# State-space scan, causal attention and gated experts over sixteen sequences

A Trainium2 kernel in raw Bass, and a series of changes to it. Each change is traced through the code, then its result is given.

Each engine runs its own queue of a prologue, one body per sequence (a hardware loop for sequences 2 to 13) and, where it needs one, a tail. In body i the engines work on the attention and scan of sequence i, the output, gating and experts of sequence i - 1, the final norm of sequence i - 2, and the projections and first norms of i + 1 and i + 2. Per head, the Tensor engine computes `scores`, the Vector engine takes `maxima`, the Scalar engine runs `exps`, the Vector and GpSimd engines split the result into fp16 halves, `turn_p` transposes them, `copy_pt` moves them into `PT` and `weigh` multiplies by V. Small buffers such as `mx`, `P32`, `Ph` and `PT` are indexed by head modulo 2 or 3. Order between engines, and most order between dependent instructions of one engine, comes from counting semaphores, whose targets are mostly computed from the sequence, head and step.

## The inputs

The reference program's inputs, by name, type and shape:

~~~text
L0_attn_x: float32 [16, 256, 128]
L0_attn_a_log: float32 [128, 16]
L0_attn_b: float32 [128, 16]
L0_attn_c: float32 [128, 16]
L0_attn_dt_w: float32 [128, 128]
L0_attn_dt_b: float32 [128]
L0_attn_conv_w: float32 [128, 1, 3]
L0_attn_conv_b: float32 [128]
L0_ffn_ln_g: float32 [128]
L0_ffn_ln_b: float32 [128]
L0_ffn_Wq: float32 [128, 1024]
L0_ffn_Wk: float32 [128, 1024]
L0_ffn_Wv: float32 [128, 1024]
L0_ffn_q_scale: float32 [16, 1, 64]
L0_ffn_k_scale: float32 [16, 1, 64]
L0_ffn_Wo: float32 [1024, 128]
L0_ffn_gate_w: float32 [128, 8]
L0_ffn_gate_b: float32 [8]
L0_ffn_w1: float32 [8, 128, 512]
L0_ffn_b1: float32 [8, 512]
L0_ffn_w2: float32 [8, 512, 128]
L0_ffn_b2: float32 [8, 128]
~~~

## The kernel

This version passes the check below. Parts that the changes do not touch are left out, as marked.

~~~python
from contextlib import ExitStack
import numpy as np
import concourse.bass as bass
from concourse import mybir
from concourse.alu_op_type import AluOpType as ALU
F32 = mybir.dt.float32
F16 = mybir.dt.float16
BF16 = mybir.dt.bfloat16
ACT = mybir.ActivationFunctionType
AX = mybir.AxisListType
NSEQ, SEQ, D = 16, 256, 128
P = 128
T = SEQ // P
H, DH = 16, 64
HD = H * DH
NE, FF = 8, 512
FC = FF // P
DS = 16
PT_ACT = (2, 6, 9, 12)
GH = 4
NG = H // GH
PC = SEQ + P
NJ = 4 * T
NT = 5 * T
WS = 64.0
LN_EPS, L2_EPS = 1e-5, 1e-12
QK_SCALE = 10.0
DT_MIN, DT_MAX = 0.001, 0.1
MASKED = -1e9
LAST = NSEQ - 1
KG, KGA = 24, 4
KN = 4
KO, KOA = 22, 4
KE = 12
KC = 5
def build(nc, x, a_log, b, c, dt_w, dt_b, conv_w, conv_b, ln_g, ln_b, Wq, Wk, Wv, q_scale, k_scale,
          Wo, gate_w, gate_b, w1, b1, w2, b2, out):
    ctx = ExitStack()
    with ctx:
        def sb(name, shape, dt=F32):
            return ctx.enter_context(nc.sbuf_tensor(name, shape, dt))
        def sem(name):
            return ctx.enter_context(nc.semaphore(name))
        ident = sb("ident", [P, P])
        ident16 = sb("ident16", [P, P], F16)
        identb = sb("identb", [P, P], BF16)
        mask = sb("mask", [P, P])
        maskb = sb("maskb", [P, P], BF16)
        wh = sb("wh", [P, 3 * HD], F16)
        wl = sb("wl", [P, 3 * HD], F16)
        w1h = sb("w1h", [P, NE * FF], F16)
        w1l = sb("w1l", [P, NE * FF], F16)
        w2s = sb("w2s", [P, NE * FC, D])
        wos = sb("wos", [P, HD // P, D])
        crow = sb("crow", [P, HD])
        dtw = sb("dtw", [P, D])
        dtwT = sb("dtwT", [P, D])
        b1r = sb("b1r", [NE * FC, P])
        b1c = sb("b1c", [P, NE * FC])
        cols = sb("cols", [P, 8])
        lng, lnb, dtb, cb = (cols[:, n:n + 1] for n in range(4))
        half_dtb = sb("half_dtb", [P, 1])
        grow = sb("grow", [P, D])
        brow = sb("brow", [P, D])
        gbrow = sb("gbrow", [P, NE])
        gws = sb("gws", [P, NE])
        b2s = sb("b2s", [NE, D])
        al = sb("al", [P, DS])
        bs = sb("bs", [P, DS])
        cs = sb("cs", [P, DS])
        bc = sb("bc", [P, DS])
# ... lines 72 to 103 left out
        QT = sb("QT", [P, H, SEQ], F16)
        KT = sb("KT", [P, H, SEQ], F16)
        KL = sb("KL", [P, H // 2, SEQ], F16)
# ... lines 107 to 112 left out
        PT = sb("PT", [P, 2, 2, 3, P], F16)
# ... lines 114 to 116 left out
        OT = sb("OT", [P, HD // P, SEQ])
# ... lines 118 to 164 left out
        bank = [ctx.enter_context(nc.psum_tensor(f"bank{n}", [P, 512], F32)) for n in range(8)]
# ... lines 166 to 180 left out
        S = {n: sem(n) for n in names}
# ... lines 182 to 192 left out
        def tiles(ap):
            return ap.rearrange("(t p) d -> p t d", p=P)
# ... lines 195 to 200 left out
        def bodies(eng, prologue, body, tail):
            prologue()
            body(0, older=False, old=False, new=True, newer=True)
            body(1, older=False, old=True, new=True, newer=True)
            with eng.Fori(2, NSEQ - 2) as i:
                body(i, older=True, old=True, new=True, newer=True)
            body(NSEQ - 2, older=True, old=True, new=True, newer=False)
            body(LAST, older=True, old=True, new=False, newer=False)
            tail()
        def from_one(eng, semaphore, value):
            if not isinstance(value, int) or value > 0:
                eng.wait_ge(semaphore, value)
        def pt_copied(s, h):
            on_act = sum(n in PT_ACT for n in range(h + 1))
            if h in PT_ACT:
                return pt_act, s * len(PT_ACT) + on_act
            return pt_dve, s * (H - len(PT_ACT)) + h + 1 - on_act
        def square_on(eng, ops, s, j):
            eng.wait_ge(qk_raw, s * NJ + j + 1)
            from_one(eng, qk_sum, s * NJ + j - 1)
            ops.tensor_tensor(sq[:, j % 2, :], raw[:, j, :], raw[:, j, :], ALU.mult).then_inc(qk_sq, 1)
# ... lines 222 to 236 left out
        def _(sp):
            def load_x(s):
                if not isinstance(s, int) or s > 0:
                    sp.wait_ge(g_vec, (s - 1) * KG + 10)
                sp.dma_start(xin[:, :, :], tiles(x[s])).then_inc(x_loaded, 16)
# ... lines 242 to 245 left out
            def store_out(s):
                sp.wait_ge(e_vec, (s + 1) * KE)
                sp.dma_start(tiles(out[s]), fin[:, :, :]).then_inc(fin_free, 16)
# ... lines 249 to 254 left out
            def prologue():
# ... lines 256 to 272 left out
                load_w1(0)
            def body(i, older, old, new, newer):
                if newer:
                    load_x(i + 2)
                if not old:
                    load_w1(1)
                if old:
                    load_xres(i)
                if older:
                    store_out(i - 2)
            def tail():
# ... lines 284 to 288 left out
        def _(pe):
# ... lines 290 to 317 left out
            def turn_qk(s, n):
# ... lines 319 to 337 left out
                last.then_inc(t_ready, 1)
            def scores(s, h, before):
                if h == 0:
                    pe.wait_ge(t_done, (s + 1) * NT)
                if h < 2 and before:
                    pe.wait_ge(gelu_done, (s - 1) * NE * FC - 2 * (1 - h))
                if h >= 2:
                    pe.wait_ge(ex_done, s * 2 * H + 2 * (h - 1))
                o, p0 = score_b[h % 2], DH * (h % 2)
                for t in range(T):
                    keys = (t + 1) * P
                    dst = o[:, t * P:t * P + keys]
                    q = QT[:, h, t * P:(t + 1) * P]
                    mm(dst, q, KT[:, h, 0:keys], start=True, stop=False)
                    mm(dst, q[p0:p0 + DH, :], KL[p0:p0 + DH, h // 2, 0:keys], start=False, stop=False)
                    last = mm(dst[:, t * P:keys], identb[:, :], maskb[:, :], start=False, stop=True)
                last.then_inc(sc_ready, 1)
# ... lines 355 to 362 left out
            def weigh(s, h, before):
                g = h // GH
                pe.wait_ge(*pt_copied(s, h))
                if h == 0:
                    pe.wait_ge(v_lo, (s + 1) * 2 * T)
                    if before:
                        pe.wait_ge(acc_done, (s - 1) * NE * T)
                if h == GH:
                    if not isinstance(s, int) or s > 0:
                        pe.wait_ge(o_vec, (s - 1) * KO + 11)
                if h % GH == 0 and g >= 2:
                    pe.wait_ge(ot_done, s * NG + g - 1)
                for t in range(T):
                    dst = sum_b[g % 2][:, (t * GH + h % GH) * DH:(t * GH + h % GH + 1) * DH]
                    terms = [(a, kb) for kb in range(t + 1) for a in ((0, Vh), (0, Vl), (1, Vh))]
                    for n, ((half, v), kb) in enumerate(terms):
                        last = mm(dst, PT[:, h % 2, half, t + kb, :], v[:, kb, h * DH:(h + 1) * DH],
                                  start=(n == 0), stop=(n == len(terms) - 1))
                last.then_inc(pv_done, 1)
# ... lines 382 to 405 left out
                        last = tr(sum_b[1][:, t * P:(t + 1) * P], z2[:, t, :], ident[:, :])
                    last.then_inc(o_tr, 1)
                elif part == 3:
                    pe.wait_ge(o_vec, s * KO + 11)
                    for t in range(T):
                        last = mm(o0[:, t * NE:(t + 1) * NE], h2T[:, t * P:(t + 1) * P], gws[:, :],
                                  start=True, stop=True)
                    last.then_inc(o_gate, 1)
                elif part == 4:
                    pe.wait_ge(o_vec, s * KO + 20)
                    for t in range(T):
                        last = tr(o1[:, t * P:(t + 1) * P], gate[:, t, :], ident[:, :])
                    last.then_inc(o_gT, 1)
                else:
                    pe.wait_ge(o_vec, s * KO + 21)
                    for t in range(T):
                        last = mm(o0[:, t * P:(t + 1) * P], gateT[0:NE, t * P:(t + 1) * P], b2s[:, :],
                                  start=True, stop=True)
                    last.then_inc(o_b2, 1)
            def expert_up(s, e):
                if e == 0:
                    pe.wait_ge(o_vec, s * KO + 13)
                for q in (2 * e, 2 * e + 1):
                    if q >= 2:
                        pe.wait_ge(gelu_done, s * NE * FC + 2 * (q - 1))
                    for m in range(2):
                        f = (2 * q + m) * P
                        dst = score_b[q % 2][:, m * SEQ:(m + 1) * SEQ]
                        mm(dst, w1h[:, f:f + P], h2h[:, :], start=True, stop=False)
                        mm(dst, w1h[:, f:f + P], h2l[:, :], start=False, stop=False)
                        last = mm(dst, w1l[:, f:f + P], h2h[:, :], start=False, stop=True)
                    last.then_inc(w1_ready, 1)
            def expert_down(s, e):
                pe.wait_ge(gelu_done, s * NE * FC + FC * (e + 1))
                if e >= 2:
                    pe.wait_ge(acc_done, s * NE * T + T * (e - 1))
                for t in range(T):
                    for m in range(FC):
                        last = mm(sum_b[e % 2][:, t * P:(t + 1) * P], hid[:, e % 2, m, t * P:(t + 1) * P],
                                  w2s[:, e * FC + m, :], start=(m == 0), stop=(m == FC - 1))
                    last.then_inc(w2_ready, 1)
            def step_sizes(s):
                pe.wait_ge(c_vec, s * KC + 3)
                pe.wait_ge(v_lo, (s + 1) * 2 * T)
                mm(misc_b[1][:, 0:SEQ], dtwT[:, :], xf[:, :], start=True, stop=True).then_inc(dt_ready, 1)
            def turn_y(s):
                pe.wait_ge(y_done, (s + 1) * DS)
                pe.wait_ge(wo_copied, s + 1)
                for t in range(T):
                    last = tr(sum_b[1][:, t * P:(t + 1) * P], y[:, t * P:(t + 1) * P], ident[:, :])
                last.then_inc(y_tr, 1)
            def heads(i, k, old, older):
                if 2 <= k < H:
                    scores(i, k, older)
                if 5 <= k < H + 5:
                    weigh(i, k - 5, older)
                if 3 <= k < H + 3:
                    turn_p(i, k - 3)
                if k in (10, 14, 18):
                    turn_o(i, (k - 10) // GH)
                if k == 21:
                    turn_o(i, NG - 1)
            def prologue():
                pe.wait_ge(const_vec, 3)
                turn(0)
                pe.wait_ge(d_cols, 16 * 7)
                tr(misc_b[1][:, 0:D], dtw[:, :], ident[:, :])
                tr(misc_b[1][:, D:D + NE * FC], b1r[:, :], ident[0:NE * FC, 0:NE * FC]).then_inc(setup_tr, 1)
                pe.wait_ge(w_low, 1)
                pe.wait_ge(setup_vec, 1)
                for j in range(NJ):
                    project(0, j)
                for n in range(4):
                    turn_qk(0, n)
                pe.wait_ge(w_low, 2)
                for j in range(2 * T):
                    project_v(0, j)
                for n in range(4, NT):
                    turn_qk(0, n)
                pe.wait_ge(v_lo, 2 * T)
                turn(1)
                step_sizes(0)
                scores(0, 0, False)
                scores(0, 1, False)
                pe.wait_ge(d_w2, 16)
                pe.wait_ge(d_wo, 16)
            def body(i, older, old, new, newer):
                for k in range(H + 1):
                    heads(i, k, old, older)
                    if old and k in (1, 2):
                        output(i - 1, k - 1, older)
                    if old and k == 4:
                        turn_y(i - 1)
                    if old and k == 7:
                        output(i - 1, 2)
                    if new and 2 <= k < 2 + NJ:
                        if k == 3:
                            pe.wait_ge(tanh_done, i + 1)
                        project(i + 1, k - 2)
                    if old and k == 10:
                        if new:
                            pe.wait_ge(qk_raw, (i + 2) * NJ - 1)
                        output(i - 1, 3)
                    if old and k == 14:
                        if new:
# ... lines 511 to 521 left out
                for m in range(NE + 2):
                    for k in (H + 1 + 2 * m, H + 2 + 2 * m):
                        heads(i, k, old, older)
                        if old and k % 2 == 1 and m < NE:
                            expert_up(i - 1, m)
                    if new and m in (NE - 1, NE):
                        scores(i + 1, m - NE + 1, old)
                    if not old and m == NE + 1:
                        pe.wait_ge(w1_low, 2)
# ... lines 531 to 560 left out
        def _(act):
            fn = nc.scalar.activation
            def with_exp_and_ln():
                nc.scalar.preload_act_table_set("natural_log_exp_and_others")
            def with_gelu_and_tanh():
                nc.scalar.preload_act_table_set("gelu_apprx_tanh_and_others")
# ... lines 567 to 570 left out
            def norm(s, n):
                act.wait_ge(g_vec, s * KG + (4, 14)[n])
                inverse_root(g_act, s * KGA + 2 * n, gmv[:, :, 1], gln[:, :], gy[:, :], eps_ln[:, :])
            def copy_raw(s, j):
                act.wait_ge(qk_ready, s * NJ + j + 1)
                fn(raw[:, j, :], misc_b[j % 2][:, :], ACT.Copy).then_inc(qk_raw, 1)
            def norm_qk(s):
                act.wait_ge(qk_sum, (s + 1) * NJ)
                inverse_root(n_act, s * 2, ssq[:, :], nln[:, :], ny[:, :], eps_l2[:, :])
# ... lines 580 to 590 left out
            def split_w1(half):
                act.wait_ge(d_w1, 16 * (half + 1))
                fn(w1h[:, half * W1COLS:(half + 1) * W1COLS], W132, ACT.Copy, scale=WS).then_inc(w1_high, 1)
            def root_o(s):
                act.wait_ge(o_vec, s * KO + 4)
                inverse_root(o_act, s * KOA, omv[:, :, 1], oln[:, :], oy[:, :], eps_ln[:, :])
            def copy_output(s):
                act.wait_ge(wo_ready, s + 1)
                fn(z2[:, :, :].rearrange("p t d -> p (t d)"), sum_b[1][:, 0:SEQ], ACT.Copy).then_inc(wo_copied, 1)
            def gate_exps(s):
                act.wait_ge(o_vec, s * KO + 17)
                for t in range(T):
                    fn(ge[:, t, :], gl[:, t, :], ACT.Exp, accum_out=gs[:, t:t + 1]).then_inc(o_act, 1)
# ... lines 604 to 642 left out
            def last_norm(s):
                act.wait_ge(e_vec, s * KE + 4)
                inverse_root(e_act, s * 2, emv[:, :, 1], eln[:, :], ey[:, :], eps_ln[:, :])
            def prologue():
                for n, src in enumerate((ln_g, ln_b, dt_b, conv_b)):
                    act.dma_start(cols[:, n:n + 1], src.unsqueeze(1)).then_inc(d_cols, 16)
                act.dma_start(cols[:, 4:7], conv_w.rearrange("p a k -> p (a k)")).then_inc(d_cols, 16)
                act.dma_start(dtw[:, :], dt_w).then_inc(d_cols, 16)
                act.dma_start(b1r[:, :], b1.rearrange("e (c p) -> (e c) p", p=P)).then_inc(d_cols, 16)
                with_exp_and_ln()
                act.wait_ge(const_vec, 3)
                norm(0, 0)
                act.wait_ge(d_w, 48)
                fn(wh[:, 0:2 * HD], W32[:, 0:2 * HD], ACT.Copy, scale=WS).then_inc(w_high, 1)
                norm(0, 1)
                fn(wh[:, 2 * HD:3 * HD], W32[:, 2 * HD:3 * HD], ACT.Copy, scale=WS).then_inc(w_high, 1)
                act.wait_ge(d_small, 16 * 10)
                fn(spt[:, 0, :], al[:, :], ACT.Abs).then_inc(setup_act, 1)
                act.wait_ge(setup_act, 1)
                fn(spt[:, 1, :], spt[:, 0, :], ACT.Exp, scale=-1.0).then_inc(setup_act, 1)
                act.wait_ge(setup_act, 2)
                fn(spt[:, 2, :], spt[:, 1, :], ACT.Ln, bias=1.0).then_inc(setup_act, 1)
                act.wait_ge(w_low, 2)
                for j in range(NJ):
                    copy_raw(0, j)
                norm_qk(0)
                for n in range(4):
                    copy_turned(0, n)
                for j in range(2 * T):
                    v_high(0, j)
                for n in range(4, NT):
                    copy_turned(0, n)
                norm(1, 0)
                norm(1, 1)
                act.wait_ge(setup_vec, 4)
                with_gelu_and_tanh()
                step_tanh(0)
                with_exp_and_ln()
            def heads(i, k):
                if k - 4 in PT_ACT:
                    copy_pt(i, k - 4)
                if k in (11, 15, 19):
                    copy_ot(i, (k - 11) // GH)
                if k == 21:
                    copy_ot(i, NG - 1)
            def body(i, older, old, new, newer):
                for k in range(H + 1):
                    if k >= 1:
                        exps(i, k - 1)
                        decay(i, k - 1)
                    if new and 3 <= k < 3 + NJ:
                        copy_raw(i + 1, k - 3)
                    heads(i, k)
                    if old and k == 3:
                        copy_output(i - 1)
                    if older and k == 1:
                        last_norm(i - 2)
                    if newer and k == 3:
                        norm(i + 2, 0)
                    if old and k == 4:
                        root_o(i - 1)
                    if newer and k == 10:
                        norm(i + 2, 1)
                    if old and k == 12:
                        gate_exps(i - 1)
                    if new and k == 12:
                        norm_qk(i + 1)
                with_gelu_and_tanh()
                for m in range(NE + 2):
                    if not old and m in (2, 6):
                        split_w1(m // 4)
                    if new and m in (2, 4):
                        v_high(i + 1, m - 2)
                        v_high(i + 1, m - 1)
                    if new and 3 <= m < 8:
                        copy_turned(i + 1, 2 * m - 6)
                        copy_turned(i + 1, 2 * m - 5)
                    for k in (H + 1 + 2 * m, H + 2 + 2 * m):
                        heads(i, k)
                    if old and m < NE:
                        gelus(i - 1, m)
                    if new and m == 7:
                        step_tanh(i + 1)
                with_exp_and_ln()
            def tail():
                last_norm(LAST - 1)
                copy_output(LAST)
                root_o(LAST)
                gate_exps(LAST)
                with_gelu_and_tanh()
                for e in range(NE):
                    gelus(LAST, e)
                with_exp_and_ln()
                last_norm(LAST)
            bodies(act, prologue, body, tail)
        @block.gpsimd
        def _(pool):
            def square(s, j):
                square_on(pool, nc.gpsimd, s, j)
            def q_scaled(s, n):
                t, w = divmod(n, 2)
                pool.wait_ge(qk_sq, s * NJ + 4 * t + w + 1)
                nc.gpsimd.tensor_tensor(raw[:, 4 * t + w, :], raw[:, 4 * t + w, :],
                                        crow[:, w * 512:(w + 1) * 512], ALU.mult).then_inc(qc_done, 1)
            def q_low(s, n):
                t, w = divmod(n, 2)
                pool.wait_ge(q_hi, s * 2 * T + n + 1)
                pair = Qs[:, t, 4 * w:4 * w + 4, :, :]
                src = raw[:, 4 * t + w, :].rearrange("p (a h d) -> p a h d", h=2, d=DH)
                nc.gpsimd.tensor_tensor(pair[:, :, 1:3, :], src, pair[:, :, 0:4:3, :], ALU.subtract
                                        ).then_inc(q_lo, 1)
            def q_unit(s, n):
                pool.wait_ge(qc_done, s * 2 * T + n + 1)
                over_norm_on(pool, nc.gpsimd, s, n, 0, q_norm)
            def k_unit(s, n):
                over_norm_on(pool, nc.gpsimd, s, n, 1, k_norm)
            def k_low(s, n):
                k_low_on(pool, nc.gpsimd, s, n)
            def p_low(s, h):
                pool.wait_ge(p_hi, s * H + h + 1)
                nc.gpsimd.tensor_tensor(Pl[:, h % 2, :], P32[:, h % 3, :], Ph[:, h % 2, :], ALU.subtract
                                        ).then_inc(p_lo, 1)
            def x_bias(s):
                pool.wait_ge(xres_loaded, 16 * (s + 1))
                from_one(pool, xy_done, s)
                nc.gpsimd.tensor_tensor(xb[:, :, :], xres[:, :, :],
                                        brow[:, :].unsqueeze(1).broadcast_to([P, T, D]), ALU.add
                                        ).then_inc(xb_done, 1)
            def prologue():
                nc.gpsimd.memset(ident[:, :], 0.0).then_inc(const_pool, 1)
                nc.gpsimd.memset(mask[:, :], 0.0).then_inc(const_pool, 1)
                pool.wait_ge(const_pool, 2)
                nc.gpsimd.affine_select(out=ident[:, :], in_=ident[:, :], compare_op=ALU.not_equal, fill=1.0,
                                        base=0, pattern=[[-1, P]], channel_multiplier=1
                                        ).then_inc(const_pool, 1)
                nc.gpsimd.affine_select(out=mask[:, :], in_=mask[:, :], compare_op=ALU.is_ge, fill=MASKED,
                                        base=0, pattern=[[-1, P]], channel_multiplier=1
                                        ).then_inc(const_pool, 1)
                pool.wait_ge(d_small, 16 * 10)
                pool.wait_ge(setup_vec, 2)
                for n in range(2 * T):
                    q_scaled(0, n)
                for n in range(2 * T):
                    q_unit(0, n)
                for n in range(2 * T):
                    q_low(0, n)
            def body(i, older, old, new, newer):
                for k in range(H + 2):
                    if old and k == 0:
                        x_bias(i - 1)
                    if new and 4 <= k < 4 + NJ:
                        square(i + 1, k - 4)
                    if 2 <= k:
                        p_low(i, k - 2)
                if new:
                    for n in range(2 * T):
                        k_unit(i + 1, n)
                    for n in range(2 * T):
                        q_scaled(i + 1, n)
                        q_unit(i + 1, n)
                        if n % 2 == 1:
                            q_low(i + 1, n - 1)
                            q_low(i + 1, n)
                    for n in range(2 * T):
                        k_low(i + 1, n)
            def tail():
                x_bias(LAST)
            bodies(pool, prologue, body, tail)
        @block.vector
        def _(dve):
            V = nc.vector
            def root_step(n, semaphore, done, root_ready, ve, y0, a, b_, dst, src, eps):
                if n == 0:
                    dve.wait_ge(semaphore, done)
                    V.tensor_scalar(ve, src, eps, None, ALU.add).then_inc(semaphore, 1)
                    dve.wait_ge(*root_ready)
                    dve.wait_ge(semaphore, done + 1)
                    V.scalar_tensor_tensor(a, y0, -0.5, ve, ALU.mult, ALU.mult).then_inc(semaphore, 1)
                elif n == 1:
                    dve.wait_ge(semaphore, done + 2)
                    V.tensor_tensor(b_, a, y0, ALU.mult).then_inc(semaphore, 1)
                else:
                    dve.wait_ge(semaphore, done + 3)
                    V.scalar_tensor_tensor(dst, b_, 1.5, y0, ALU.add, ALU.mult).then_inc(semaphore, 1)
            def stats(semaphore, src, st6):
                for t in range(T):
                    V.bn_stats(st6[:, t, :], src(t)).then_inc(semaphore, 1)
            def aggregate(semaphore, done, st6, mv):
                dve.wait_ge(semaphore, done)
                V.memset(pad[:, :], 0.0)
                for t in range(T):
                    V.bn_aggr(mv[:, t, :], st6[:, t, :]).then_inc(semaphore, 1)
            def normalise(semaphore, done, dst, src, mv, r):
                dve.wait_ge(semaphore, done)
                for t in range(T):
                    V.tensor_scalar(dst[:, t, :], src(t), mv[:, t, 0:1], r[:, t:t + 1],
                                    ALU.subtract, ALU.mult).then_inc(semaphore, 1)
            def g_step(s, n):
                at = s * KG
                if n < 12:
                    src = (lambda t: xin[:, t, :]) if n < 6 else (lambda t: xn[:, t, :])
                    at += 10 * (n // 6)
                if n in (0, 6):
                    if n == 0:
                        dve.wait_ge(x_loaded, 16 * (s + 1))
                    else:
                        dve.wait_ge(g_vec, at)
                    stats(g_vec, src, gst)
                elif n in (1, 7):
                    aggregate(g_vec, at + 2, gst, gmv)
                elif n in (2, 3, 4, 8, 9, 10):
                    root_step(n % 6 - 2, g_vec, at + 4, (g_act, s * KGA + 2 + 2 * (n // 6)), gve[:, :],
                              gy[:, :], gu[:, :], gw[:, :], gr[:, :], gmv[:, :, 1], LN_EPS)
                elif n in (5, 11):
                    normalise(g_vec, at + 8, (xn, z)[n // 6], src, gmv, gr)
                elif n == 12:
                    dve.wait_ge(g_tr, s + 1)
                    V.tensor_copy(xnT[:, 1:SEQ + 1], misc_b[0][:, 0:SEQ]).then_inc(g_vec, 1)
                    V.tensor_scalar(hT[:, :], misc_b[0][:, SEQ:2 * SEQ], lng, lnb, ALU.mult, ALU.add
                                    ).then_inc(g_vec, 1)
                elif n == 13:
                    dve.wait_ge(g_vec, at + 22)
                    V.tensor_copy(hTh[:, :], hT[:, :]).then_inc(g_vec, 1)
                else:
                    dve.wait_ge(g_vec, at + 23)
                    V.tensor_tensor(hTl[:, :], hT[:, :], hTh[:, :], ALU.subtract).then_inc(g_vec, 1)
# ... lines 869 to 877 left out
            def norm_step(s, n):
                if n == 0:
                    dve.wait_ge(qk_sum, (s + 1) * NJ)
                from_zero = s * KN
                if n == 0:
                    V.tensor_scalar(nve[:, :], ssq[:, :], L2_EPS * WS * WS, None, ALU.add).then_inc(n_vec, 1)
                    dve.wait_ge(n_act, s * 2 + 2)
                    dve.wait_ge(n_vec, from_zero + 1)
                    V.scalar_tensor_tensor(nu[:, :], ny[:, :], -0.5, nve[:, :], ALU.mult, ALU.mult
                                           ).then_inc(n_vec, 1)
                elif n == 1:
                    dve.wait_ge(n_vec, from_zero + 2)
                    V.tensor_tensor(nw[:, :], nu[:, :], ny[:, :], ALU.mult).then_inc(n_vec, 1)
                else:
                    dve.wait_ge(n_vec, from_zero + 3)
                    V.scalar_tensor_tensor(nr[:, :], nw[:, :], 1.5, ny[:, :], ALU.add, ALU.mult
                                           ).then_inc(n_vec, 1)
# ... lines 895 to 900 left out
            def v_low(s, j):
                t, w = divmod(j, 2)
                dve.wait_ge(v_hi, s * 2 * T + j + 1)
                V.scalar_tensor_tensor(Vl[:, t, w * 512:(w + 1) * 512], misc_b[j % 2][:, :], 1.0 / WS,
                                       Vh[:, t, w * 512:(w + 1) * 512], ALU.mult, ALU.subtract
                                       ).then_inc(v_lo, 1)
            def maxima(s, h):
                dve.wait_ge(sc_ready, s * H + h + 1)
                for t in range(T):
                    V.tensor_reduce(mx[:, h % 2, t:t + 1], score_b[h % 2][:, t * P:t * P + (t + 1) * P], AX.X,
                                    ALU.max, negate=True).then_inc(mx_done, 1)
            def p_high(s, h):
                dve.wait_ge(ex_done, s * 2 * H + 2 * h + 2)
                from_one(dve, pt_ready, s * H + h - 1)
                V.tensor_copy(Ph[:, h % 2, :], P32[:, h % 3, :]).then_inc(p_hi, 1)
# ... lines 916 to 920 left out
            def inverse_sums(s, g):
                dve.wait_ge(ex_done, s * 2 * H + 2 * GH * (g + 1))
                V.reciprocal(rr[:, g % 2, :], rs[:, g, :, :].rearrange("p t h -> p (t h)")).then_inc(rr_done, 1)
# ... lines 924 to 982 left out
            def add_expert(s, e, t):
                if t == 0:
                    dve.wait_ge(w2_ready, s * NE * T + (e + 1) * T)
                if e > 0:
                    dve.wait_ge(acc_done, s * NE * T + (e - 1) * T + t + 1)
                elif t == 0:
                    dve.wait_ge(o_vec, (s + 1) * KO)
                V.scalar_tensor_tensor(acc[:, t, :], sum_b[e % 2][:, t * P:(t + 1) * P],
                                       gate[:, t, e:e + 1], acc[:, t, :], ALU.mult, ALU.add
                                       ).then_inc(acc_done, 1)
# ... lines 993 to 1001 left out
            def step_inputs(s, n):
                if n == 0:
                    dve.wait_ge(tanh_done, s + 1)
                    half = 0.5 * (DT_MAX - DT_MIN)
                    V.tensor_scalar(dt[:, :], th[:, :], half, half + DT_MIN, ALU.mult, ALU.add
                                    ).then_inc(c_vec, 1)
                else:
                    dve.wait_ge(c_vec, s * KC + 4)
                    V.tensor_tensor(u[:, :], dt[:, :], xf[:, :], ALU.mult).then_inc(c_vec, 1)
# ... lines 1011 to 1053 left out
            def prologue():
                V.memset(pad[:, :], 0.0).then_inc(fin_free, 16)
                V.memset(eps_ln[:, :], LN_EPS)
                V.memset(eps_l2[:, :], L2_EPS * WS * WS)
                V.memset(xnT[:, :], 0.0)
                V.memset(gate[:, :, :].rearrange("p t e -> p (t e)"), 0.0)
                dve.wait_ge(const_pool, 4)
                V.tensor_copy(ident16[:, :], ident[:, :]).then_inc(const_vec, 1)
                V.tensor_copy(identb[:, :], ident[:, :]).then_inc(const_vec, 1)
                V.tensor_copy(maskb[:, :], mask[:, :]).then_inc(const_vec, 1)
                for n in range(12):
                    g_step(0, n)
                for n, (c0, c1) in enumerate(((0, 2 * HD), (2 * HD, 3 * HD))):
                    dve.wait_ge(w_high, n + 1)
                    V.scalar_tensor_tensor(wl[:, c0:c1], W32[:, c0:c1], WS, wh[:, c0:c1],
                                           ALU.mult, ALU.subtract).then_inc(w_low, 1)
                    if n == 0:
                        dve.wait_ge(d_cols, 16 * 7)
                        for part in range(12, 15):
                            g_step(0, part)
                        dve.wait_ge(setup_tr, 1)
                        V.tensor_copy(dtwT[:, :], misc_b[1][:, 0:D])
                        V.tensor_copy(b1c[:, :], misc_b[1][:, D:D + NE * FC]).then_inc(setup_vec, 1)
                V.tensor_scalar(half_dtb[:, :], dtb, 0.5, None, ALU.mult)
                dve.wait_ge(d_small, 16 * 10)
                V.tensor_tensor(bc[:, :], bs[:, :], cs[:, :], ALU.mult)
                V.scalar_tensor_tensor(crow[:, :], crow[:, :], QK_SCALE, krow, ALU.mult, ALU.mult
                                       ).then_inc(setup_vec, 1)
                dve.wait_ge(setup_vec, 2)
                for j in range(NJ):
                    square_on(dve, V, 0, j)
                    qk_sums(0, j)
                    if j < 3:
                        convolve(0, j)
                dve.wait_ge(setup_act, 3)
                V.scalar_tensor_tensor(spt[:, 3, :], al[:, :], 0.0, spt[:, 2, :], ALU.max, ALU.add
                                       ).then_inc(setup_vec, 1)
                dve.wait_ge(setup_vec, 3)
                V.tensor_scalar(negA[:, :], spt[:, 3, :], -1.0, None, ALU.mult).then_inc(setup_vec, 1)
                for n in range(3):
                    norm_step(0, n)
                for n in range(2 * T):
                    over_norm_on(dve, V, 0, n, 1, k_norm)
                    k_high(0, n)
                for n in range(2 * T):
                    q_high(0, n)
                for j in range(2 * T):
                    v_low(0, j)
                for n in range(2 * T):
                    k_low_on(dve, V, 0, n)
                for n in range(15):
                    g_step(1, n)
                maxima(0, 0)
                step_inputs(0, 0)
                step_inputs(0, 1)
            def split_w1(half):
                dve.wait_ge(w1_high, half + 1)
                V.scalar_tensor_tensor(w1l[:, half * W1COLS:(half + 1) * W1COLS], W132, WS,
                                       w1h[:, half * W1COLS:(half + 1) * W1COLS], ALU.mult, ALU.subtract
                                       ).then_inc(w1_low, 1)
            E_AT = {(1, 0): 0, (1, 2): 1, (3, 0): 2, (3, 1): 3, (3, 2): 4, (4, 0): 5, (5, 0): 6, (5, 2): 7}
            G_AT = {(2, 0): 0, (2, 2): 1, (7, 1): 2, (7, 2): 3, (8, 1): 4, (9, 0): 5, (9, 1): 6, (9, 2): 7,
                    (12, 0): 8, (12, 1): 9, (12, 2): 10}
            O_AT = {(4, 1): 0, (4, 2): 1, (6, 0): 2, (6, 1): 3, (6, 2): 4, (7, 0): 5, (8, 0): 6, (8, 2): 7,
                    (10, 0): 8, (11, 0): 9, (11, 1): 10, (11, 2): 11, (13, 0): 12, (13, 2): 13, (15, 0): 14,
                    (16, 1): 15}
            N_AT = {(14, 0): 0, (14, 1): 1, (14, 2): 2}
            def body(i, older, old, new, newer):
                def between(k, place):
                    if older and (k, place) in E_AT:
                        e_step(i - 2, E_AT[k, place])
                    if newer and (k, place) in G_AT:
                        g_step(i + 2, G_AT[k, place])
                    if old and (k, place) in O_AT:
                        o_step(i - 1, O_AT[k, place])
                    if new and (k, place) in N_AT:
                        norm_step(i + 1, N_AT[k, place])
                for k in range(H + 1):
                    j = k - 5
                    if k >= 2:
                        maxima(i, k - 1)
                    if k >= 2:
                        p_high(i, k - 2)
                    if old and k == 6:
                        add_y(i - 1)
                    between(k, 0)
                    if k >= 9 and k % GH == 1:
                        inverse_sums(i, (k - 9) // GH)
                    if k >= 4 and k - 4 not in PT_ACT:
                        copy_pt(i, k - 4)
                    if new and 0 <= j < NJ:
                        qk_sums(i + 1, j)
                    between(k, 1)
                    if k >= 9 and k % GH == 1:
                        divide(i, (k - 9) // GH)
                    between(k, 2)
                for m in range(NE + 2):
                    if m == 0:
                        p_high(i, H - 1)
                        inverse_sums(i, 2)
                        divide(i, 2)
                        copy_pt(i, H - 3)
                        copy_pt(i, H - 2)
                        inverse_sums(i, 3)
                    if new and m == NE:
                        maxima(i + 1, 0)
                        step_inputs(i + 1, 0)
                        step_inputs(i + 1, 1)
                    if old and m >= 2:
                        add_expert(i - 1, m - 2, 0)
                    if m == 1:
                        copy_pt(i, H - 1)
                    if new and m in (1, 2):
                        k_high(i + 1, 2 * m - 2)
                        k_high(i + 1, 2 * m - 1)
                    if new and m in (2, 3):
                        q_high(i + 1, 2 * m - 4)
                        q_high(i + 1, 2 * m - 3)
                    if m < NE:
                        scan(i, 2 * m)
                    if old and m >= 2:
                        add_expert(i - 1, m - 2, 1)
                    if m < NE:
                        scan(i, 2 * m + 1)
                        add_state(i, 2 * m)
                    if newer and m == 0:
                        g_step(i + 2, 11)
                    if not old and m in (2, 6):
                        split_w1(m // 4)
                    if new and m in (2, 4):
                        v_low(i + 1, m - 2)
                        v_low(i + 1, m - 1)
                    if new and m in (2, 3, 4):
                        convolve(i + 1, m - 2)
                    if newer and m == 7:
                        g_step(i + 2, 12)
                    if m < NE:
                        add_state(i, 2 * m + 1)
                    if newer and m == 7:
                        g_step(i + 2, 13)
                        g_step(i + 2, 14)
                    if m == 1:
                        divide(i, 3)
            def tail():
                for n in range(8):
                    e_step(LAST - 1, n)
                add_y(LAST)
                for n in range(16):
                    o_step(LAST, n)
                for e in range(NE):
                    add_expert(LAST, e, 0)
                    add_expert(LAST, e, 1)
                for n in range(8):
                    e_step(LAST, n)
            bodies(dve, prologue, body, tail)
_INS = ['x', 'a_log', 'b', 'c', 'dt_w', 'dt_b', 'conv_w', 'conv_b']
_FFN = ['ln_g', 'ln_b', 'Wq', 'Wk', 'Wv', 'q_scale', 'k_scale', 'Wo', 'gate_w', 'gate_b', 'w1', 'b1', 'w2', 'b2']
def kernel(**inputs):
    import concourse.bacc as bacc
    from concourse.bass_utils import run_bass_kernel_spmd
    nc = bacc.Bacc("TRN2", target_bir_lowering=False, num_devices=1)
    arrays, args = {}, []
    for name in [f"L0_attn_{n}" for n in _INS] + [f"L0_ffn_{n}" for n in _FFN]:
        a = np.ascontiguousarray(inputs[name])
        arrays[f"in_{name}"] = a
        args.append(nc.dram_tensor(f"in_{name}", a.shape, mybir.dt.from_np(a.dtype), kind="ExternalInput").ap())
    shape = inputs["L0_attn_x"].shape
    args.append(nc.dram_tensor("out_dram", shape, F32, kind="ExternalOutput").ap())
# ... lines 1222 to 1225 left out
~~~

## The check

Each version is built for the chip and then run in the instruction-level simulator with its race detector on. The run must end, and the outputs must be finite and agree with the reference within bounds. A version can fail by a data race (a PSUM bank conflict among them), a semaphore race, a deadlock, NaN or inf, wrong values, a read of memory that it has not written, or a refusal by the build. The simulator fills memory that was never written with NaN and refuses most reads of bytes that still belong to an earlier tile.

## Change 1, to the kernel above

~~~diff
--- before.py
+++ after.py
@@ -16,7 +16,7 @@
 NE, FF = 8, 512
 FC = FF // P
 DS = 16
-PT_ACT = (2, 6, 9, 12)
+PT_ACT = (1, 3, 5, 8, 10, 12, 14)
 GH = 4
 NG = H // GH
 PC = SEQ + P
~~~

The change replaces the four heads in `PT_ACT` with seven, so that `copy_pt` for heads 1, 3, 5, 8, 10, 12 and 14 is assigned to the Scalar engine. Two things are to be checked: whether each head's `copy_pt` is issued once per sequence, on the engine whose semaphore `pt_copied` names, and whether every write of `PT[:, h % 2]` follows the `weigh` of head `h - 2`.

The Scalar body calls `copy_pt(i, k - 4)` under `if k - 4 in PT_ACT:` with k running to 36, so it issues all seven heads, head 14 at k == 18. The Vector line `if k >= 4 and k - 4 not in PT_ACT:` ends at k == 16 and issues heads 0, 2, 4, 6, 7, 9 and 11. At m == 0 the Vector body then calls `copy_pt(i, H - 3)` and `copy_pt(i, H - 2)` without asking `PT_ACT`. Head 14 is copied by both engines.

Head 14 writes `PT[:, 0]`, which `weigh` of head 12 read before. An order behind that `weigh` holds both copies alike and does not separate them. `weigh(i, 14)` awaits only `pt_act`. Ahead of its copy, Vector's `p_high(i, H - 1)` awaits `exps` of head 15, issued on Scalar at k == 16, before the copy at k == 18.

Both engines thus read the same `turn_p` result in one PSUM bank unordered; the Trainium skill's page "PSUM — Partial Sum Buffer" counts two reads as a collision. The surplus `pt_dve` increment, ten against nine, would release `weigh(i, 15)` early, but head 14's copy comes first.

Verdict: it fails with a data race.

Result: the version failed with a data race.

~~~text
PsumBankConflict: PSUM bank conflict (core 0): DVE READ(bank2) and the earlier Activation READ(bank2) both use PSUM bank 2, partitions 0-31, and nothing orders them: the earlier instruction is Activation instruction #116 and engine DVE is only synchronized with Activation instructions through #115. Two engines may not access one 2048-byte PSUM bank within the same 32-partition quadrant at the same time, reads included and whether or not their bytes overlap (here partitions 0-127 on Activation and 0-127 on DVE): the bank is one single-ported RAM per partition and the hardware does not arbitrate. On trn2 the NEFF runs to completion and NRT reports TRAINIUM_NC_ERROR_TYPE_PSUM_COLLISION (NRT_EXEC_COMPLETED_WITH_ERR, code 1004), a colliding read can return corrupted data and a colliding Activation or DVE write is mostly dropped; measured for every pairing of a PE write, an Activation read or write and a DVE read or write in one block, clean across quadrants and across banks. Order the two with a semaphore wait, or put them on different banks. (neuron-cc's scheduler fences such pairs, in a pass concourse does not run; Tile serializes the accesses to each PSUM bank.)
[cut]
~~~

## Change 2, to the kernel above

~~~diff
--- before.py
+++ after.py
@@ -16,7 +16,7 @@
 NE, FF = 8, 512
 FC = FF // P
 DS = 16
-PT_ACT = (2, 6, 9, 12)
+PT_ACT = (2, 7, 8, 10, 12, 13)
 GH = 4
 NG = H // GH
 PC = SEQ + P
~~~

The change sets `PT_ACT` to heads 2, 7, 8, 10, 12 and 13, which assigns six `copy_pt` calls per sequence to the Scalar engine instead of four. Two things are to be checked: whether the Scalar engine's copies of neighbouring heads wait on nothing that is queued behind them, and whether the Scalar and Vector bodies together issue each head's `copy_pt` exactly once, matching the counts in `pt_copied`.

Scalar copies head h at k == h + 4: heads 7 and 8 at 11 and 12, heads 12 and 13 at 16 and 17. On the Tensor engine `turn_p(i, h)` and `weigh(i, h - 2)` stand at k == h + 3. There `scores(i, h + 3)`, where that head exists, awaits `exps` of head h + 1, Scalar step h + 2, and `weigh(i, h - 2)` awaits a copy of step h + 2. The Scalar instructions among these are ahead in the Scalar queue, and the Vector copies stand at Vector step h + 2, so the neighbouring copies wait on no copy behind them.

The Vector loop over k issues heads 0, 1, 3, 4, 5, 6, 9 and 11. At m == 0 it also calls `copy_pt(i, H - 3)`, head 13, unconditionally, then head 14, and head 15 at m == 1. That is 11 calls where `pt_copied` counts H - 6 = 10, and head 13 has two copies.

Before its own, Vector has awaited `ex_done` for head 15 in `p_high(i, H - 1)`, Scalar step 16. Scalar's copy of head 13 is at step 17, not covered. Two engines read one PSUM bank unordered, a collision by the Trainium skill's page "PSUM — Partial Sum Buffer". The early `pt_dve` count would mislead only `weigh(i, 14)` and later heads.

Verdict: it fails with a data race.

Result: the version failed with a data race.

~~~text
PsumBankConflict: PSUM bank conflict (core 0): DVE READ(bank3) and the earlier Activation READ(bank3) both use PSUM bank 3, partitions 0-31, and nothing orders them: the earlier instruction is Activation instruction #115 and engine DVE is only synchronized with Activation instructions through #112. Two engines may not access one 2048-byte PSUM bank within the same 32-partition quadrant at the same time, reads included and whether or not their bytes overlap (here partitions 0-127 on Activation and 0-127 on DVE): the bank is one single-ported RAM per partition and the hardware does not arbitrate. On trn2 the NEFF runs to completion and NRT reports TRAINIUM_NC_ERROR_TYPE_PSUM_COLLISION (NRT_EXEC_COMPLETED_WITH_ERR, code 1004), a colliding read can return corrupted data and a colliding Activation or DVE write is mostly dropped; measured for every pairing of a PE write, an Activation read or write and a DVE read or write in one block, clean across quadrants and across banks. Order the two with a semaphore wait, or put them on different banks. (neuron-cc's scheduler fences such pairs, in a pass concourse does not run; Tile serializes the accesses to each PSUM bank.)
[cut]
~~~

## Change 3, to the kernel above

This one passes the check and is taken as given; some later changes start from it.

~~~diff
--- before.py
+++ after.py
@@ -16,7 +16,7 @@
 NE, FF = 8, 512
 FC = FF // P
 DS = 16
-PT_ACT = (2, 6, 9, 12)
+PT_ACT = (2, 5, 7, 10, 12)
 GH = 4
 NG = H // GH
 PC = SEQ + P
~~~

## Change 4, on top of change 3

~~~diff
--- before.py
+++ after.py
@@ -16,7 +16,7 @@
 NE, FF = 8, 512
 FC = FF // P
 DS = 16
-PT_ACT = (2, 5, 7, 10, 12)
+PT_ACT = (0, 2, 4, 9, 10, 11, 12, 13)
 GH = 4
 NG = H // GH
 PC = SEQ + P
~~~

The change sets `PT_ACT` to eight heads, adding 0, 4, 9, 11 and 13 to the Scalar engine's `copy_pt` calls and returning 5 and 7 to the Vector engine. Two things are to be checked: whether the Vector body issues `copy_pt` for exactly the heads outside `PT_ACT`, and whether the run of heads 9 to 13 on the Scalar engine leaves `turn_p`, `copy_pt` and `weigh` free of a circular wait.

Outside `PT_ACT` lie heads 1, 3, 5, 6, 7, 8, 14 and 15, eight heads, and `pt_copied` counts H - 8 = 8 Vector increments per sequence. The Vector line `if k >= 4 and k - 4 not in PT_ACT:` issues the first six. The calls at m == 0 test nothing: `copy_pt(i, H - 3)` is head 13, which Scalar also issues, at k == 17 under `if k - 4 in PT_ACT:`. The Vector body makes nine calls, and head 13 is copied twice.

For heads 9 to 13 Scalar copies stand at k == 13 to 17. Each needs `turn_p(i, h)` from Tensor step h + 3, where `weigh(i, h - 2)` awaits a copy of Scalar step h + 2 or earlier Vector work. `weigh(i, h)` follows at step h + 5. The run closes no circle.

The double call decides. Vector's preceding `p_high(i, H - 1)` awaits `exps` of head 15, Scalar step 16; Scalar's copy of head 13 comes after it. Both engines read the bank that holds the turned head 13 with no order between them, and two engines may not read one PSUM bank within the same 32-partition quadrant unordered. `weigh(i, 14)`, whose `pt_dve` target of 7 the extra increment fills, is met later.

Verdict: it fails with a data race.

Result: the version failed with a data race.

~~~text
PsumBankConflict: PSUM bank conflict (core 0): DVE READ(bank3) and the earlier Activation READ(bank3) both use PSUM bank 3, partitions 0-31, and nothing orders them: the earlier instruction is Activation instruction #117 and engine DVE is only synchronized with Activation instructions through #114. Two engines may not access one 2048-byte PSUM bank within the same 32-partition quadrant at the same time, reads included and whether or not their bytes overlap (here partitions 0-127 on Activation and 0-127 on DVE): the bank is one single-ported RAM per partition and the hardware does not arbitrate. On trn2 the NEFF runs to completion and NRT reports TRAINIUM_NC_ERROR_TYPE_PSUM_COLLISION (NRT_EXEC_COMPLETED_WITH_ERR, code 1004), a colliding read can return corrupted data and a colliding Activation or DVE write is mostly dropped; measured for every pairing of a PE write, an Activation read or write and a DVE read or write in one block, clean across quadrants and across banks. Order the two with a semaphore wait, or put them on different banks. (neuron-cc's scheduler fences such pairs, in a pass concourse does not run; Tile serializes the accesses to each PSUM bank.)
[cut]
~~~

## Change 5, on top of change 3

~~~diff
--- before.py
+++ after.py
@@ -455,7 +455,9 @@
                     last = tr(sum_b[1][:, t * P:(t + 1) * P], y[:, t * P:(t + 1) * P], ident[:, :])
                 last.then_inc(y_tr, 1)
             def heads(i, k, old, older):
-                if 2 <= k < H:
+                if k == 1:
+                    scores(i, 2, older)
+                if 3 <= k < H:
                     scores(i, k, older)
                 if 5 <= k < H + 5:
                     weigh(i, k - 5, older)
@@ -695,7 +697,7 @@
                     heads(i, k)
                     if old and k == 3:
                         copy_output(i - 1)
-                    if older and k == 1:
+                    if older and k == 2:
                         last_norm(i - 2)
                     if newer and k == 3:
                         norm(i + 2, 0)
@@ -790,10 +792,10 @@
                 for k in range(H + 2):
                     if old and k == 0:
                         x_bias(i - 1)
+                    if 2 <= k:
+                        p_low(i, k - 2)
                     if new and 4 <= k < 4 + NJ:
                         square(i + 1, k - 4)
-                    if 2 <= k:
-                        p_low(i, k - 2)
                 if new:
                     for n in range(2 * T):
                         k_unit(i + 1, n)
@@ -1104,6 +1106,7 @@
                 for n in range(15):
                     g_step(1, n)
                 maxima(0, 0)
+                maxima(0, 1)
                 step_inputs(0, 0)
                 step_inputs(0, 1)
             def split_w1(half):
@@ -1111,8 +1114,8 @@
                 V.scalar_tensor_tensor(w1l[:, half * W1COLS:(half + 1) * W1COLS], W132, WS,
                                        w1h[:, half * W1COLS:(half + 1) * W1COLS], ALU.mult, ALU.subtract
                                        ).then_inc(w1_low, 1)
-            E_AT = {(1, 0): 0, (1, 2): 1, (3, 0): 2, (3, 1): 3, (3, 2): 4, (4, 0): 5, (5, 0): 6, (5, 2): 7}
-            G_AT = {(2, 0): 0, (2, 2): 1, (7, 1): 2, (7, 2): 3, (8, 1): 4, (9, 0): 5, (9, 1): 6, (9, 2): 7,
+            E_AT = {(1, 0): 0, (1, 2): 1, (3, 1): 2, (3, 2): 3, (4, 0): 4, (4, 2): 5, (5, 0): 6, (5, 2): 7}
+            G_AT = {(1, 1): 0, (2, 0): 1, (7, 1): 2, (7, 2): 3, (8, 1): 4, (9, 0): 5, (9, 1): 6, (9, 2): 7,
                     (12, 0): 8, (12, 1): 9, (12, 2): 10}
             O_AT = {(4, 1): 0, (4, 2): 1, (6, 0): 2, (6, 1): 3, (6, 2): 4, (7, 0): 5, (8, 0): 6, (8, 2): 7,
                     (10, 0): 8, (11, 0): 9, (11, 1): 10, (11, 2): 11, (13, 0): 12, (13, 2): 13, (15, 0): 14,
@@ -1130,7 +1133,7 @@
                         norm_step(i + 1, N_AT[k, place])
                 for k in range(H + 1):
                     j = k - 5
-                    if k >= 2:
+                    if k >= 3:
                         maxima(i, k - 1)
                     if k >= 2:
                         p_high(i, k - 2)
@@ -1159,6 +1162,8 @@
                         maxima(i + 1, 0)
                         step_inputs(i + 1, 0)
                         step_inputs(i + 1, 1)
+                    if new and m == NE + 1:
+                        maxima(i + 1, 1)
                     if old and m >= 2:
                         add_expert(i - 1, m - 2, 0)
                     if m == 1:
~~~

The change issues `scores(i, 2)` and head 1's `maxima` earlier, shifts `last_norm` and some `e_step` and `g_step` slots, and puts `p_low` ahead of `square` on GpSimd. Two things are to be checked: whether `square` behind `p_low` still reaches `qk_sums` without a circular wait, and whether `maxima(i + 1, 1)` finds its `sc_ready` count reachable and its `mx` slot already read.

At GpSimd step k, `p_low(i, k - 2)` awaits `p_high(i, k - 2)`, which Vector issues at step k ahead of `qk_sums(i + 1, k - 5)`. That sum uses the `square` of GpSimd step k - 1. `square(i + 1, k - 4)` itself awaits `copy_raw` and `qk_sums` of step k - 1, so no circle closes. `maxima(i + 1, 1)` at m == 9 awaits `scores(i + 1, 1)`, Tensor m == 8, and `p_high(i, H - 1)` at m == 0 has awaited head 15's `exps`, the last reader of `mx[:, 1, :]`.

What decides is `pad`. `aggregate` runs `V.memset(pad[:, :], 0.0)` after one wait. From i == 2 Vector issues `g_step` part 0, two `bn_stats`, at (1, 1), and `e_step` part 1, which by the `e_vec` count of 4 that `last_norm` awaits is the aggregate into `emv`, at (1, 2). `g_step` part 1 at (2, 0) awaits `g_vec` at + 2, those two `bn_stats`, issued before the other memset. The waits of `p_high(i, 0)` between them, on `exps(i, 0)` and an earlier sequence's `pt_ready`, do not cover it either.

Queue order is no completion, as the Trainium skill's page "VectorE: DVE Perf Modes" says. Both memsets store 0.0, so a chip would keep the same value; the race detector still refuses the unordered writes.

Verdict: it fails with a data race.

Result: the version failed with a data race.

~~~text
RaceCondition: Single-core race (core 0)
WRITE(pad) without proper synchronization with prior op WRITE(pad) which is DVE instruction #473, but this WRITE is only synchronized with DVE instructions through #472.
Prior Instruction I-7355 : DVE Memset wait:S[e_vec]>=R[DVE_tmp_7352] out=[dt.float32@pad_set:[[1, 128], [1, 1]]] mode=Const constant=0 
Current Instruction I-7378 : DVE Memset wait:S[g_vec]>=R[DVE_tmp_7375] out=[dt.float32@pad_set:[[1, 128], [1, 1]]] mode=Const constant=0 
~~~

## Change 6, on top of change 3

This one passes the check and is taken as given; later changes start from it.

~~~diff
--- before.py
+++ after.py
@@ -455,7 +455,9 @@
                     last = tr(sum_b[1][:, t * P:(t + 1) * P], y[:, t * P:(t + 1) * P], ident[:, :])
                 last.then_inc(y_tr, 1)
             def heads(i, k, old, older):
-                if 2 <= k < H:
+                if k == 1:
+                    scores(i, 2, older)
+                if 3 <= k < H:
                     scores(i, k, older)
                 if 5 <= k < H + 5:
                     weigh(i, k - 5, older)
@@ -695,7 +697,7 @@
                     heads(i, k)
                     if old and k == 3:
                         copy_output(i - 1)
-                    if older and k == 1:
+                    if older and k == 2:
                         last_norm(i - 2)
                     if newer and k == 3:
                         norm(i + 2, 0)
@@ -1104,6 +1106,7 @@
                 for n in range(15):
                     g_step(1, n)
                 maxima(0, 0)
+                maxima(0, 1)
                 step_inputs(0, 0)
                 step_inputs(0, 1)
             def split_w1(half):
@@ -1111,7 +1114,7 @@
                 V.scalar_tensor_tensor(w1l[:, half * W1COLS:(half + 1) * W1COLS], W132, WS,
                                        w1h[:, half * W1COLS:(half + 1) * W1COLS], ALU.mult, ALU.subtract
                                        ).then_inc(w1_low, 1)
-            E_AT = {(1, 0): 0, (1, 2): 1, (3, 0): 2, (3, 1): 3, (3, 2): 4, (4, 0): 5, (5, 0): 6, (5, 2): 7}
+            E_AT = {(1, 0): 0, (1, 2): 1, (3, 1): 2, (3, 2): 3, (4, 0): 4, (4, 2): 5, (5, 0): 6, (5, 2): 7}
             G_AT = {(2, 0): 0, (2, 2): 1, (7, 1): 2, (7, 2): 3, (8, 1): 4, (9, 0): 5, (9, 1): 6, (9, 2): 7,
                     (12, 0): 8, (12, 1): 9, (12, 2): 10}
             O_AT = {(4, 1): 0, (4, 2): 1, (6, 0): 2, (6, 1): 3, (6, 2): 4, (7, 0): 5, (8, 0): 6, (8, 2): 7,
@@ -1130,7 +1133,7 @@
                         norm_step(i + 1, N_AT[k, place])
                 for k in range(H + 1):
                     j = k - 5
-                    if k >= 2:
+                    if k >= 3:
                         maxima(i, k - 1)
                     if k >= 2:
                         p_high(i, k - 2)
@@ -1159,6 +1162,8 @@
                         maxima(i + 1, 0)
                         step_inputs(i + 1, 0)
                         step_inputs(i + 1, 1)
+                    if new and m == NE + 1:
+                        maxima(i + 1, 1)
                     if old and m >= 2:
                         add_expert(i - 1, m - 2, 0)
                     if m == 1:
~~~

## Change 7, on top of change 6

~~~diff
--- before.py
+++ after.py
@@ -697,7 +697,7 @@
                     heads(i, k)
                     if old and k == 3:
                         copy_output(i - 1)
-                    if older and k == 2:
+                    if older and k == 1:
                         last_norm(i - 2)
                     if newer and k == 3:
                         norm(i + 2, 0)
@@ -705,7 +705,7 @@
                         root_o(i - 1)
                     if newer and k == 10:
                         norm(i + 2, 1)
-                    if old and k == 12:
+                    if old and k == 13:
                         gate_exps(i - 1)
                     if new and k == 12:
                         norm_qk(i + 1)
@@ -1114,7 +1114,7 @@
                 V.scalar_tensor_tensor(w1l[:, half * W1COLS:(half + 1) * W1COLS], W132, WS,
                                        w1h[:, half * W1COLS:(half + 1) * W1COLS], ALU.mult, ALU.subtract
                                        ).then_inc(w1_low, 1)
-            E_AT = {(1, 0): 0, (1, 2): 1, (3, 1): 2, (3, 2): 3, (4, 0): 4, (4, 2): 5, (5, 0): 6, (5, 2): 7}
+            E_AT = {(1, 0): 0, (1, 2): 1, (3, 0): 2, (3, 1): 3, (3, 2): 4, (4, 0): 5, (5, 0): 6, (5, 2): 7}
             G_AT = {(2, 0): 0, (2, 2): 1, (7, 1): 2, (7, 2): 3, (8, 1): 4, (9, 0): 5, (9, 1): 6, (9, 2): 7,
                     (12, 0): 8, (12, 1): 9, (12, 2): 10}
             O_AT = {(4, 1): 0, (4, 2): 1, (6, 0): 2, (6, 1): 3, (6, 2): 4, (7, 0): 5, (8, 0): 6, (8, 2): 7,
~~~

The change returns `last_norm` to `k == 1` and `E_AT` to its earlier slots, and moves `gate_exps` from `k == 12` to `k == 13` on the Scalar engine. Two things are to be checked: whether everything ahead of `gate_exps` in the Scalar queue can finish while the Vector engine waits in `o_step` at `(13, 0)`, and whether `last_norm` gets its `e_vec` count before `e_step` at `(3, 0)` needs `e_act`.

At k == 13 Scalar issues `exps(i, 12)` and `decay(i, 12)` ahead of `gate_exps(i - 1)`; `heads` adds no copy, since head 9 is not in `PT_ACT`. `exps(i, 12)` needs `maxima(i, 12)`, the first Vector call at k == 13, ahead of `between(k, 0)`. `decay(i, 12)` feeds `scan`, and Vector's `p_high(i, H - 1)` already awaits `exps` behind it before the first `scan`. From k == 12, `norm_qk(i + 1)` awaits `qk_sum` at (i + 2) * 8, whose last part `qk_sums(i + 1, 7)` Vector issues at k == 12. `O_AT` has no slot between (11, 2) and (13, 0), so the `o_vec` count of 17 is also complete. Nothing ahead of `gate_exps` needs Vector past (13, 0).

`last_norm(i - 2)` at k == 1 awaits `e_vec` at (i - 2) * 12 + 4, from the parts at (1, 0) and (1, 2). Up to there Vector's body has only those parts, so no wait on Scalar step 1 holds them. Ahead of it Scalar has `exps(i, 0)` and `decay(i, 0)`. Of that step Vector's `p_high(i, 0)` at k == 2 needs the `exps` alone, and `e_step` at (3, 0) then finds `e_act` raised.

Verdict: it passes the check.

Result: the version passed the check.
